# A change to a kernel

A Trainium2 kernel in Tile for eight cores. Each change is traced through the code before it is run; then its result is given, and at the end why.

## The inputs

From the reference program:

~~~python
kernel_name = 'mk_xattn_ffn_d1_seqx_r2_f4ff48'
~~~

The reference program's inputs, by name, type and shape, before any split over the cores:

~~~text
x: bfloat16 [2, 1024, 512]
ctx_768: bfloat16 [2, 2048, 384]
L0_xattn_ln1_g: bfloat16 [512]
L0_xattn_ln1_b: bfloat16 [512]
L0_xattn_ln2_g: bfloat16 [384]
L0_xattn_ln2_b: bfloat16 [384]
L0_xattn_Wq: bfloat16 [512, 512]
L0_xattn_bq: bfloat16 [512]
L0_xattn_Wk: bfloat16 [384, 512]
L0_xattn_bk: bfloat16 [512]
L0_xattn_Wv: bfloat16 [384, 512]
L0_xattn_bv: bfloat16 [512]
L0_xattn_Wo: bfloat16 [512, 512]
L0_xattn_bo: bfloat16 [512]
L0_ffn_q_node_w: bfloat16 [15, 512]
L0_ffn_q_node_b: bfloat16 [15]
L0_ffn_q_w1: bfloat16 [16, 512, 64]
L0_ffn_q_b1: bfloat16 [16, 64]
L0_ffn_q_w2: bfloat16 [16, 64, 512]
L0_ffn_q_b2: bfloat16 [16, 512]
L0_ffn_k_node_w: bfloat16 [15, 512]
L0_ffn_k_node_b: bfloat16 [15]
L0_ffn_k_w1: bfloat16 [16, 512, 64]
L0_ffn_k_b1: bfloat16 [16, 64]
L0_ffn_k_w2: bfloat16 [16, 64, 512]
L0_ffn_k_b2: bfloat16 [16, 512]
L0_ffn_v_node_w: bfloat16 [15, 512]
L0_ffn_v_node_b: bfloat16 [15]
L0_ffn_v_w1: bfloat16 [16, 512, 64]
L0_ffn_v_b1: bfloat16 [16, 64]
L0_ffn_v_w2: bfloat16 [16, 64, 512]
L0_ffn_v_b2: bfloat16 [16, 512]
~~~

## The kernel

This version passes the check below.

~~~python
import concourse.tile as tile
import concourse.bass as bass
from concourse import mybir
import numpy as np
from contextlib import ExitStack
from concourse.masks import make_identity
from concourse.kernels.custom_comms.operand import DstId, remote_transfer
from concourse.libnrt import (TRN2_NUM_CORES_PER_NODE, PhysicalAddress, get_dma_mask_from_physical,
                              logical_to_physical_core_id)
F32 = mybir.dt.float32
BF = mybir.dt.bfloat16
R = mybir.dt.float32r
H = mybir.dt.float16
AF = mybir.ActivationFunctionType
OP = mybir.AluOpType
AX = mybir.AxisListType
EPS = 1e-5
BIG = 1e30
GROUPS = [list(range(8))]
def input_shard_spec():
    return {"x": ("core_a", ("core_b", "hbm"), None), "ctx_768": ("core_a", ("core_b", "hbm"), None)}
def arm_phys(arm, rank):
    lg = arm.logical - arm.logical % 8 + rank
    lg = lg % TRN2_NUM_CORES_PER_NODE
    return logical_to_physical_core_id(lg, arm.node_id_4, trn_type="TRN2")
class Exchange:
    def __init__(self, tc, pieces):
        self.tc, self.pieces, self.held = tc, pieces, True
        self.block = tc.collective(replica_groups=GROUPS, shared_outs=[piece[0] for piece in pieces], sems=1 + len(pieces))
        self.cc = self.block.__enter__()
        self.passed = self.cc.remote_sem_update_broadcast(self.cc.sems[-1]).ins
    def send(self, which, everyone=True):
        cc = self.cc
        for arm in self.tc.SwitchCoreId([mybir.EngineType.Pool], n=4 * TRN2_NUM_CORES_PER_NODE):
            me = arm.logical % 8
            for i in which:
                out, src, targets, count = self.pieces[i]
                taken, transfers = 0, []
                for rank, dst, engines in targets(me):
                    phys = arm_phys(arm, rank)
                    free = get_dma_mask_from_physical(arm.pa.phys, phys) & ~taken
                    mask = sum([1 << e for e in range(16) if free >> e & 1][:engines])
                    assert bin(mask).count("1") == engines
                    taken |= mask
                    pa = PhysicalAddress.from_phys(phys)
                    transfers.append(remote_transfer(dst_ids=[DstId(rid=pa.rid, pnc=pa.pnc)], dma_engine_mask=mask,
                                                     remote_sem=cc.sems[i].sem, src=src, dst=dst))
                if transfers:
                    cc.remote_dma_fused(transfers)
                if not everyone and me == 0:
                    cc.wait_inc(cc.sems[i], count, acquire=[out])
        if everyone:
            for i in which:
                cc.wait_inc(cc.sems[i], self.pieces[i][3], acquire=[self.pieces[i][0]])
        if self.held:
            cc.wait_inc(cc.sems[-1], self.passed.remote_sem_inc(), acquire=[self.pieces[-1][0]])
            self.held = False
    def close(self):
        self.block.__exit__(None, None, None)
def to_mates(mine, others):
    def to(j):
        return lambda me: [(me - me % 4 + (me - j) % 4, others[j - 1], 16)]
    return [(others[j - 1], mine, to(j), 16) for j in (1, 2, 3)]
def to_first(out, src):
    return out, src, lambda me: [(0, out[:, me - 1], 8)] if me else [], 56
def routing_tree():
    tree = np.zeros((96, 96), np.float32)
    for i in range(3):
        for leaf in range(16):
            n = 0
            for lv in range(4):
                right = leaf >> (3 - lv) & 1
                tree[32 * i + n, 32 * i + leaf] = 1.0 if right else -1.0
                n = 2 * n + 1 + right
    return tree
def kernel(tc, ins, outs):
    with ExitStack() as es:
        es.enter_context(tc.manual_schedule())
        emit(tc, ins, outs, es)
def emit(tc, ins, outs, es):
    nc = tc.nc
    V, S, G, T = nc.vector, nc.scalar, nc.gpsimd, nc.tensor
    x = ins["x"]
    ctx = ins["ctx_768"]
    def W(n):
        h = ins["L0_xattn_" + n]
        return h[tuple(slice(None) for _ in h.shape)]
    def F(t, n):
        h = ins["L0_ffn_" + t + "_" + n]
        return h[tuple(slice(None) for _ in h.shape)]
    sb = es.enter_context(tc.tile_pool(name="sb", bufs=1))
    wk = es.enter_context(tc.tile_pool(name="wk", bufs=2))
    ps = es.enter_context(tc.tile_pool(name="ps", bufs=8, space=bass.MemoryType.PSUM))
    ea_cm = tc.tile_pool(name="ea", bufs=1)
    ea = ea_cm.__enter__()
    def pst(shape, dt=F32):
        return ps.tile(shape, dt, name="pb", tag="pb")
    def flat(tile3):
        return tile3[:].rearrange("p a b -> p (a b)")
    def tile_t(t):
        return slice(128 * t, 128 * t + 128)
    S.preload_act_table_set("natural_log_exp_and_others")
    rows = sb.tile([6, 512], BF, name="rows")
    V.memset(rows[:], 0.0)
    xt = sb.tile([128, 2, 512], BF, name="xt")
    cx = ea.tile([128, 4, 384], BF, name="cx")
    wqb = ea.tile([128, 4, 512], BF, name="wqb")
    wkb = ea.tile([128, 3, 512], BF, name="wkb")
    wvb = ea.tile([128, 3, 512], BF, name="wvb")
    wob = ea.tile([128, 4, 512], BF, name="wob")
    row1 = sb.tile([1, 512], BF, name="row1")
    def load_row(dst, n):
        nc.sync.dma_start(out=dst, in_=W(n).rearrange("(a d) -> a d", a=1))
    for t in range(2):
        nc.sync.dma_start(out=xt[:, t], in_=x[0][128 * t:128 * t + 128, :])
    load_row(row1[:], "ln1_g")
    nc.sync.dma_start(out=wkb[:], in_=W("Wk").rearrange("(k p) e -> p k e", p=128))
    nc.sync.dma_start(out=cx[:, 0:2], in_=ctx[0][0:256].rearrange("(t p) d -> p t d", p=128))
    nc.sync.dma_start(out=wqb[:], in_=W("Wq").rearrange("(k p) e -> p k e", p=128))
    nc.sync.dma_start(out=cx[:, 2:4], in_=ctx[0][256:512].rearrange("(t p) d -> p t d", p=128))
    for i, (n, c) in enumerate([("ln1_b", 512), ("bq", 512), ("ln2_g", 384), ("ln2_b", 384), ("bv", 512), ("bo", 512)]):
        load_row(rows[i:i + 1, 0:c], n)
    nc.sync.dma_start(out=wvb[:], in_=W("Wv").rearrange("(k p) e -> p k e", p=128))
    nc.sync.dma_start(out=wob[:], in_=W("Wo").rearrange("(k p) e -> p k e", p=128))
    idb = sb.tile([128, 128], BF, name="idb")
    make_identity(nc, idb[:])
    xho = ea.tile([128, 4, 384], H, name="xho")
    xhTo = ea.tile([128, 3, 512], H, name="xhTo")
    x1T = ea.tile([128, 2, 4, 256], BF, name="x1T")
    qT = ea.tile([128, 2, 4, 256], BF, name="qT")
    wkT = ea.tile([128, 4, 384], BF, name="wkT")
    Sc = ea.tile([128, 2, 2048], F32, name="Sc")
    uT = ea.tile([128, 2, 3, 256], H, name="uT")
    xhTm = [ea.tile([128, 3, 512], H, name="xhTm%d" % j) for j in range(3)]
    xhm = [ea.tile([128, 4, 384], H, name="xhm%d" % j) for j in range(3)]
    PT = ea.tile([128, 2, 16, 128], H, name="PT")
    Pm = ea.tile([128, 2, 2048], H, name="Pm")
    warm = sb.tile([128, 512], BF, name="warm")
    V.memset(warm[:], 0.0)
    idf = sb.tile([128, 128], F32, name="idf")
    V.tensor_copy(idf[:], idb[:])
    idh = sb.tile([128, 128], H, name="idh")
    V.tensor_copy(idh[:], idb[:])
    eps1 = sb.tile([128, 1], F32, name="eps1")
    V.memset(eps1[:], EPS * EPS)
    eps2 = sb.tile([128, 1], F32, name="eps2")
    V.memset(eps2[:], EPS)
    ones = sb.tile([1, 128], BF, name="ones")
    V.memset(ones[:], 1.0)
    nodw = sb.tile([96, 512], BF, name="nodw")
    nodb = sb.tile([1, 96], BF, name="nodb")
    b1r = sb.tile([24, 128], BF, name="b1r")
    b2m = {t: sb.tile([96, 512], BF, name="b2m" + t) for t in "qkv"}
    V.memset(nodw[:], 0.0)
    V.memset(nodb[:], 0.0)
    for t in "kvq":
        V.memset(b2m[t][:], 0.0)
    for i, t in enumerate("kvq"):
        nc.sync.dma_start(out=nodw[32 * i:32 * i + 15, :], in_=F(t, "node_w"))
        nc.sync.dma_start(out=nodb[:, 32 * i:32 * i + 15], in_=F(t, "node_b").rearrange("(a d) -> a d", a=1))
        nc.sync.dma_start(out=b1r[8 * i:8 * i + 8, :], in_=F(t, "b1").rearrange("l h -> (l h)").rearrange("(j p) -> j p", p=128))
        nc.sync.dma_start(out=b2m[t][32 * i:32 * i + 16, :], in_=F(t, "b2"))
    treef = sb.tile([96, 96], F32, name="treef")
    table = nc.inline_tensor(routing_tree())
    nc.sync.dma_start(out=treef[:], in_=table[:, :])
    w1 = {t: sb.tile([128, 4, 16, 64], BF, name="w1" + t) for t in "kvq"}
    w2 = {t: sb.tile([128, 8, 512], BF, name="w2" + t) for t in "kvq"}
    def load_w(t):
        for k in range(4):
            nc.sync.dma_start(out=w1[t][:, k], in_=F(t, "w1")[:, 128 * k:128 * k + 128, :].rearrange("l p h -> p l h"))
        nc.sync.dma_start(out=w2[t][:], in_=F(t, "w2").rearrange("l h o -> (l h) o").rearrange("(k p) o -> p k o", p=128))
    def stats(src, out_mv):
        st = wk.tile([128, 6], F32, name="st", tag="st", bufs=4)
        V.bn_stats(out=st[:], in_=src)
        V.bn_aggr(out=out_mv, in_=st[:])
    p = pst([128, 512])
    for i in range(9):
        T.matmul(p[:], warm[:, 0:128], warm[:], start=True, stop=True)
    vecb = sb.tile([128, 4, 8], BF, name="vecb")
    vecf = sb.tile([128, 4, 8], F32, name="vecf")
    g1, g2 = vecf[:, :, 0], vecf[:, :, 3]
    cmv = sb.tile([128, 4, 2], F32, name="cmv")
    crs = sb.tile([128, 4], F32, name="crs")
    cnb = sb.tile([128, 4], F32, name="cnb")
    xmv = sb.tile([128, 2, 2], F32, name="xmv")
    xr = sb.tile([128, 2], F32, name="xr")
    xn = wk.tile([128, 2, 512], F32, name="xn", tag="xn", bufs=1)
    def ctx_rstd(sl):
        S.activation(crs[:, sl], cmv[:, sl, 1], AF.Ln, bias=eps2[:])
        S.activation(crs[:, sl], crs[:, sl], AF.Exp, scale=-0.5)
    def ctx_shift(sl):
        V.scalar_tensor_tensor(cnb[:, sl], cmv[:, sl, 0], -1.0, crs[:, sl], op0=OP.mult, op1=OP.mult)
    def ctx_norm(i):
        G.tensor_scalar(xho[:, i, :], cx[:, i, :], crs[:, i:i + 1], cnb[:, i:i + 1], op0=OP.mult, op1=OP.add)
    xnb = sb.tile([128, 1], F32, name="xnb")
    for t in range(2):
        stats(xt[:, t, :], xmv[:, t, :])
    S.activation(xr[:], xmv[:, :, 1], AF.Ln, bias=eps1[:], scale=1.0 + EPS)
    S.activation(xr[:], xr[:], AF.Exp, scale=-0.5)
    V.scalar_tensor_tensor(xnb[:], xmv[:, 1, 0:1], -1.0, xr[:, 1:2], op0=OP.mult, op1=OP.mult)
    V.tensor_scalar(xn[:, 0, :], xt[:, 0, :], xmv[:, 0, 0:1], xr[:, 0:1], op0=OP.subtract, op1=OP.mult)
    S.activation(xn[:, 1, :], xt[:, 1, :], AF.Identity, scale=xr[:, 1:2], bias=xnb[:])
    for e in range(0, 4, 2):
        p = pst([128, 2, 384], BF)
        for ee in range(2):
            for k in range(3):
                T.transpose(p[:, ee, 128 * k:128 * k + 128], wkb[:, k, tile_t(e + ee)], idb[:])
        (V.tensor_copy if e == 0 else S.copy)(wkT[:, e:e + 2, :], p[:])
    pr = pst([128, 4, 16], BF)
    for k in range(4):
        T.transpose(pr[:, k, 0:1], row1[:, 128 * k:128 * k + 128], idb[0:1, 0:1])
    V.tensor_copy(vecf[:, :, 0], pr[:, :, 0])
    px = [pst([128, 2, 256]) for k in range(2)]
    px = [px[k // 2][:, k % 2] for k in range(4)]
    for t in range(2):
        for k in range(4):
            T.transpose(px[k][:, tile_t(t)], xn[:, t, tile_t(k)], idf[:])
    for K in range(4):
        S.activation(x1T[:, 0, K, :], px[K], AF.Copy, scale=g1[:, K:K + 1])
    pq = [pst([128, 256]) for e in range(4)]
    def query(h, ks):
        for k in ks:
            for e in range(4):
                T.matmul(pq[e][:], wqb[:, k, tile_t(e)], x1T[:, h, k, :], start=(h == 0 and k == 0), stop=(h == 1 and k == 3))
    query(0, (0, 1))
    for k in range(4):
        T.transpose(pr[:, k, 8:14], rows[:, 128 * k:128 * k + 128], idb[0:6, 0:6])
    query(0, (2, 3))
    def x1_lo(K):
        V.scalar_tensor_tensor(x1T[:, 1, K, :], px[K], g1[:, K:K + 1], x1T[:, 0, K, :], op0=OP.mult, op1=OP.subtract)
    cst = wk.tile([128, 4, 6], F32, name="cst", tag="cst", bufs=1)
    V.bn_stats(out=cst[:, 0], in_=cx[:, 0, :])
    V.bn_stats(out=cst[:, 1], in_=cx[:, 1, :])
    V.bn_stats(out=cst[:, 2], in_=cx[:, 2, :])
    V.bn_stats(out=cst[:, 3], in_=cx[:, 3, :])
    for i in range(4):
        V.bn_aggr(out=cmv[:, i, :], in_=cst[:, i])
    V.tensor_copy(vecf[:, :, 1:7], pr[:, :, 8:14])
    V.tensor_copy(vecb[:, :, 1:7], pr[:, :, 8:14])
    x1_lo(0)
    ctx_rstd(slice(0, 4))
    bqv = sb.tile([128, 4], F32, name="bqv")
    pbq = pst([128, 4])
    for e in range(4):
        for k in range(4):
            T.matmul(pbq[:, e:e + 1], wqb[:, k, tile_t(e)], vecb[:, k, 1:2], start=(k == 0), stop=(k == 3))
    x1_lo(1)
    ctx_shift(slice(0, 4))
    ctx_norm(1)
    for i in (0, 3):
        S.activation(xho[:, i, :], cx[:, i, :], AF.Identity, scale=crs[:, i:i + 1], bias=cnb[:, i:i + 1])
    x1_lo(2)
    x1_lo(3)
    V.tensor_scalar(xho[:, 2, :], cx[:, 2, :], crs[:, 2:3], cnb[:, 2:3], op0=OP.mult, op1=OP.add)
    V.tensor_tensor(bqv[:], pbq[:], vecf[:, :, 2], op=OP.add)
    query(1, (0, 1, 2))
    for d in range(3):
        p = pst([128, 4, 128], H)
        for i in range(4):
            T.transpose(p[:, i, :], xho[:, i, 128 * d:128 * d + 128], idh[:])
        V.tensor_copy(xhTo[:, d, :], p[:].rearrange("p a b -> p (a b)"))
        if d == 1:
            query(1, (3,))
    for e in range(4):
        S.activation(qT[:, 0, e, :], pq[e][:], AF.Identity, bias=bqv[:, e:e + 1])
    ex = Exchange(tc, to_mates(flat(xhTo), [flat(m) for m in xhTm]) + to_mates(flat(xho), [flat(m) for m in xhm]))
    ex.send(range(6))
    ex.close()
    xhT, xh = [xhTo] + xhTm, [xho] + xhm
    for e in range(4):
        V.scalar_tensor_tensor(qT[:, 1, e, :], pq[e][:], bqv[:, e:e + 1], qT[:, 0, e, :], op0=OP.add, op1=OP.subtract)
    tvp = sb.tile([128, 4, 2], BF, name="tvp")
    tv = sb.tile([128, 4], F32, name="tv")
    pv = pst([128, 4])
    for e in range(4):
        for k in range(3):
            T.matmul(pv[:, e:e + 1], wvb[:, k, tile_t(e)], vecb[:, k, 4:5], start=(k == 0), stop=(k == 2))
    V.tensor_tensor(tv[:], pv[:], vecf[:, :, 5], op=OP.add)
    V.tensor_copy(tvp[:, :, 0], tv[:])
    V.tensor_tensor(tvp[:, :, 1], tv[:], tvp[:, :, 0], op=OP.subtract)
    pu = [pst([128, 256]) for d in range(3)]
    for h, order in enumerate(([(d, e) for e in range(4) for d in range(3)], [(d, e) for d in range(3) for e in range(4)])):
        for d, e in order:
            T.matmul(pu[d][:], wkT[:, e, tile_t(d)], qT[:, h, e, :], start=(h == 0 and e == 0), stop=(h == 1 and e == 3))
    for d in range(3):
        S.activation(uT[:, 0, d, :], pu[d][:], AF.Copy, scale=g2[:, d:d + 1])
        V.scalar_tensor_tensor(uT[:, 1, d, :], pu[d][:], g2[:, d:d + 1], uT[:, 0, d, :], op0=OP.mult, op1=OP.subtract)
    for t in "kvq":
        V.memset(w1[t][0:1, 0, 0, 0:1], 0.0)
        load_w(t)
    SC1 = 512 ** -0.5
    rl = sb.tile([128, 2], F32, name="rl")
    nms = {}
    x1 = sb.tile([128, 2, 512], F32, name="x1")
    xc = sb.tile([128, 2, 512], F32, name="xc")
    def cross(t, between):
        mx = wk.tile([128, 4], F32, name="mx", tag="mx")
        for c in range(4):
            p = pst([128, 512])
            for h in range(2):
                for d in range(3):
                    T.matmul(p[:], uT[:, h, d, tile_t(t)], xhT[c][:, d, :],
                             start=(h == 0 and d == 0), stop=(h == 1 and d == 2))
            V.tensor_scalar(Sc[:, t, 512 * c:512 * c + 512], p[:], SC1, None, op0=OP.mult, op1=OP.max,
                            accum_out=mx[:, c:c + 1])
            between(c)
        nm = wk.tile([128, 1], F32, name="nm", tag="nm")
        V.tensor_reduce(nm[:], mx[:], axis=AX.X, op=OP.max, negate=True)
        nms[t] = nm
    lsum = sb.tile([128, 2, 2], F32, name="lsum")
    def soft(t):
        for h in range(2):
            S.activation(Pm[:, t, 1024 * h:1024 * h + 1024], Sc[:, t, 1024 * h:1024 * h + 1024], AF.Exp,
                         bias=nms[t][:], accum_out=lsum[:, t, h:h + 1])
    def row_scale(t):
        ls = wk.tile([128, 1], F32, name="ls", tag="ls")
        V.tensor_tensor(ls[:], lsum[:, t, 0:1], lsum[:, t, 1:2], op=OP.add)
        V.reciprocal(rl[:, t:t + 1], ls[:])
    def flip(t, h):
        p = pst([128, 8, 128], H)
        for i in range(8):
            T.transpose(p[:, i, :], Pm[:, t, 1024 * h + 128 * i:1024 * h + 128 * i + 128], idh[:])
        V.tensor_copy(PT[:, t, 8 * h:8 * h + 8, :], p[:])
    po, oTs, x1p = {}, {}, {}
    def pv_half(t, h, ds=range(3)):
        if h == 0:
            po[t] = pst([128, 3, 128])
        elif 0 in ds:
            oTs[t] = wk.tile([128, 2, 3, 128], BF, name="oT", tag="oT")
        for d in ds:
            for i in range(8 * h, 8 * h + 8):
                T.matmul(po[t][:, d, :], xh[i // 4][:, i % 4, tile_t(d)], PT[:, t, i, :],
                         start=(d == 0 and i == 0), stop=(d == 2 and i == 15))
    def pair(t):
        for d in range(3):
            S.activation(oTs[t][:, 0, d], po[t][:, d], AF.Copy, scale=g2[:, d:d + 1])
        for d in range(3):
            V.scalar_tensor_tensor(oTs[t][:, 1, d], po[t][:, d], g2[:, d:d + 1], oTs[t][:, 0, d], op0=OP.mult, op1=OP.subtract)
    pvT, vTs = {}, {}
    def value(t):
        pvT[t] = [pst([128, 2, 128]) for i in range(2)]
        vTs[t] = wk.tile([128, 2, 4, 128], BF, name="vT", tag="vT")
        for i in range(2):
            for ee in range(2):
                e = 2 * i + ee
                for h in range(2):
                    for d in range(3):
                        T.matmul(pvT[t][i][:, ee, :], wvb[:, d, tile_t(e)], oTs[t][:, h, d, :], start=(ee == 0 and h == 0 and d == 0),
                                 stop=(ee == 1 and h == 1 and d == 2))
            S.copy(vTs[t][:, 0, 2 * i:2 * i + 2], pvT[t][i][:])
            if t == 0:
                value_lo(t, i)
    def value_lo(t, i):
        e = slice(2 * i, 2 * i + 2)
        V.tensor_tensor(vTs[t][:, 1, e], pvT[t][i][:], vTs[t][:, 0, e], op=OP.subtract)
    def project(t, halves):
        if halves[0] == 0:
            x1p[t] = pst([128, 512])
        for h in halves:
            for e in range(4):
                T.matmul(x1p[t][:], vTs[t][:, h, e, :], wob[:, e, :], start=(h == 0 and e == 0), stop=(h == 1 and e == 3))
    zh = sb.tile([128, 2, 512], H, name="zh")
    zl = sb.tile([128, 2, 512], H, name="zl")
    zT = sb.tile([128, 2, 4, 256], H, name="zT")
    selT = sb.tile([96, 256], H, name="selT")
    zst = {}
    def residual(t):
        V.scalar_tensor_tensor(x1[:, t, :], x1p[t][:], rl[:, t:t + 1], xc[:, t, :], op0=OP.mult, op1=OP.add)
        mv = wk.tile([128, 2], F32, name="mv", tag="mv")
        stats(x1[:, t, :], mv[:])
        zr = wk.tile([128, 1], F32, name="zr", tag="zr")
        S.activation(zr[:], mv[:, 1:2], AF.Ln, bias=eps2[:])
        S.activation(zr[:], zr[:], AF.Exp, scale=-0.5)
        zst[t] = (mv, zr)
    def znorm(t):
        mv, zr = zst[t]
        zf = wk.tile([128, 512], F32, name="zf", tag="zf")
        nmr = wk.tile([128, 1], F32, name="nmr", tag="nmr")
        V.tensor_scalar(zh[:, t, :], x1[:, t, :], mv[:, 0:1], zr[:], op0=OP.subtract, op1=OP.mult)
        V.scalar_tensor_tensor(nmr[:], mv[:, 0:1], -1.0, zr[:], op0=OP.mult, op1=OP.mult)
        S.activation(zf[:], x1[:, t, :], AF.Identity, scale=zr[:], bias=nmr[:])
        zst[t] = zf
    def znorm_lo(t):
        V.tensor_tensor(zl[:, t, :], zst[t][:], zh[:, t, :], op=OP.subtract)
    def zflip(t, h):
        zz = (zh, zl)[h]
        p = pst([128, 4, 128], H)
        for k in range(4):
            T.transpose(p[:, k, :], zz[:, t, 128 * k:128 * k + 128], idh[:])
        (S.copy if h == 1 else V.tensor_copy)(zT[:, h, :, tile_t(t)], p[:])
    rt = {}
    def route_a(t):
        pr = pst([96, 128])
        for h in range(2):
            for k in range(4):
                T.matmul(pr[:], nwT[:, k, :], zT[:, h, k, tile_t(t)], start=(h == 0 and k == 0), stop=(h == 1 and k == 3))
        bits = wk.tile([96, 128], BF, name="bits", tag="bits")
        V.tensor_scalar(bits[:], pr[:], nb[:], 0.5, op0=OP.is_ge, op1=OP.subtract)
        rt[t] = bits
    def route_b(t):
        pl = pst([96, 128])
        T.matmul(pl[:], tree[:], rt[t][:], start=True, stop=True)
        V.tensor_scalar(selT[:, tile_t(t)], pl[:], 1.75, None, op0=OP.is_ge)
    nwT = sb.tile([128, 4, 96], BF, name="nwT")
    nb = sb.tile([96, 1], F32, name="nb")
    pf = {}
    def const_row():
        pc = pst([128, 512])
        for c in range(4):
            for h in range(2):
                T.matmul(pc[:, tile_t(c)], pcp[:, h, c:c + 1].to_broadcast([128, 128]), idb[:],
                         start=(c == 0 and h == 0), stop=(c == 3 and h == 1))
        for t in range(2):
            V.tensor_tensor(xc[:, t, :], pc[:], xt[:, t, :], op=OP.add)
    b1c = sb.tile([128, 24], F32, name="b1c")
    def nodes():
        pn = pst([128, 4, 128], BF)
        for k in range(4):
            T.transpose(pn[:, k, 0:96], nodw[:, 128 * k:128 * k + 128], idb[0:96, 0:96])
        pb = pst([128, 32], BF)
        T.transpose(pb[:, 0:24], b1r[:], idb[0:24, 0:24])
        pc = pst([96, 1])
        T.matmul(pc[:], nodb[:], ones[:, 0:1], start=True, stop=True)
        return pn, pb, pc
    def nodes_out(pn, pb, pc):
        V.tensor_copy(nwT[:], pn[:, :, 0:96])
        V.tensor_copy(b1c[:], pb[:, 0:24])
        V.tensor_scalar(nb[:], pc[:], -1.0, None, op0=OP.mult)
    pcv = sb.tile([128, 4], F32, name="pcv")
    pcp = sb.tile([128, 2, 4], BF, name="pcp")
    def between0(c):
        if c:
            return
        pv = pst([128, 4, 2])
        for c in range(4):
            for e in range(4):
                T.matmul(pv[:, c, :], wob[:, e, tile_t(c)], tvp[:, e, :], start=(c == 0 and e == 0), stop=(c == 3 and e == 3))
        V.tensor_tensor(pcv[:], pv[:, :, 0], vecf[:, :, 6], op=OP.add)
        V.tensor_tensor(pcv[:], pv[:, :, 1], pcv[:], op=OP.add)
        V.tensor_copy(pcp[:, 0], pcv[:])
        V.tensor_tensor(pcp[:, 1], pcv[:], pcp[:, 0], op=OP.subtract)
    def between1(c):
        if c == 0:
            const_row()
        elif c in (1, 2):
            flip(0, c - 1)
    cross(0, between0)
    soft(0)
    tree = sb.tile([96, 96], BF, name="tree")
    G.tensor_copy(tree[:], treef[:])
    cross(1, between1)
    soft(1)
    row_scale(0)
    pv_half(0, 0)
    pv_half(0, 1, (0, 1))
    flip(1, 0)
    pv_half(0, 1, (2,))
    flip(1, 1)
    pair(0)
    pv_half(1, 0)
    value(0)
    pv_half(1, 1)
    pair(1)
    project(0, (0, 1))
    value(1)
    residual(0)
    pn = nodes()
    value_lo(1, 0)
    value_lo(1, 1)
    znorm(0)
    project(1, (0,))
    zflip(0, 0)
    nodes_out(*pn)
    znorm_lo(0)
    project(1, (1,))
    row_scale(1)
    def up(ty, t, half):
        p = pst([128, 4, 128])
        for jj in range(4):
            for k in range(4):
                T.matmul(p[:, jj, :], w1[ty][:, k, 8 * half + 2 * jj:8 * half + 2 * jj + 2, :].rearrange("p a b -> p (a b)"),
                         zT[:, 0, k, tile_t(t)], start=(jj == 0 and k == 0), stop=(jj == 3 and k == 3))
        return p
    k0 = up("k", 0, 0)
    zflip(0, 1)
    residual(1)
    ea_cm.__exit__(None, None, None)
    la = es.enter_context(tc.tile_pool(name="la", bufs=1, reuse_waits="tile"))
    hTs = {t: la.tile([128, 8, 256], H, name="hT" + t) for t in "kvq"}
    kT = la.tile([128, 4, 256], H, name="kT")
    vv = la.tile([128, 2, 512], H, name="vv")
    q2 = la.tile([128, 4, 256], H, name="q2")
    kTm = [la.tile([128, 4, 256], H, name="kTm%d" % j) for j in range(3)]
    vm = [la.tile([128, 2, 512], H, name="vm%d" % j) for j in range(3)]
    parts = [(t, slice(256 * c, 256 * c + 256)) for t in range(2) for c in range(2)]
    ob_all = [la.tile([128, 7, 256], BF, name="oball%d" % i) for i in range(4)]
    ob = [la.tile([128, 256], BF, name="ob%d" % i) for i in range(4)]
    msk = [la.tile([128, 3, 8, 128], H, name="msk%d" % t) for t in range(2)]
    scr = es.enter_context(tc.tile_pool(name="dr", bufs=1, space=bass.MemoryType.DRAM))
    leaves = [scr.tile([2, 48, 128], H, name="leaves%d" % t) for t in range(2)]
    def spread(t):
        nc.sync.dma_start(out=leaves[t][:].rearrange("l r n -> r l n"), in_=selT[:, tile_t(t)])
        for nets in (slice(0, 1), slice(1, 3)):
            for l in range(2):
                src = leaves[t][l].rearrange("(i j) n -> i j n", i=3)[nets, 0:8].unsqueeze(0)
                nc.sync.dma_start(out=msk[t][64 * l:64 * l + 64, nets],
                                  in_=src.to_broadcast([64, nets.stop - nets.start, 8, 128]))
    def hidden(ty, t, half, p):
        i = 8 * "kvq".index(ty) + 4 * half
        if half == 0:
            for jj in range(4):
                S.activation(hTs[ty][:, jj, tile_t(t)], p[:, jj, :], AF.Relu, bias=b1c[:, i + jj:i + jj + 1])
        else:
            V.tensor_tensor(hTs[ty][:, 4:8, tile_t(t)], p[:], b1c[:, i:i + 4].unsqueeze(2).to_broadcast([128, 4, 128]), op=OP.add)
    def gate(ty, t):
        i = "kvq".index(ty)
        h = hTs[ty][:, 0:4, tile_t(t)]
        V.tensor_tensor(h, h, msk[t][:, i, 0:4], op=OP.mult)
        h = hTs[ty][:, 4:8, tile_t(t)]
        V.scalar_tensor_tensor(h, h, 0.0, msk[t][:, i, 4:8], op0=OP.max, op1=OP.mult)
    def out_t(ty, dst, t):
        p = pst([128, 4, 128])
        for o in range(4):
            T.matmul(p[:, o, :], b2m[ty][:, tile_t(o)], selT[:, tile_t(t)], start=True, stop=False)
            for j in range(8):
                T.matmul(p[:, o, :], w2[ty][:, j, tile_t(o)], hTs[ty][:, j, tile_t(t)], start=False, stop=(j == 7))
        if t == 0 or ty == "q":
            S.copy(dst[:, :, tile_t(t)], p[:])
        else:
            V.tensor_copy(dst[:, :, tile_t(t)], p[:])
    def out_v(t):
        p = pst([128, 512])
        T.matmul(p[:], selT[:, tile_t(t)], b2m["v"][:], start=True, stop=False)
        for j in range(8):
            T.matmul(p[:], hTs["v"][:, j, tile_t(t)], w2["v"][:, j, :], start=False, stop=(j == 7))
        if t == 0:
            S.copy(vv[:, t, :], p[:])
        else:
            V.tensor_copy(vv[:, t, :], p[:])
    def ups(ty, t):
        for half in range(2):
            hidden(ty, t, half, up(ty, t, half))
    k1 = up("k", 0, 1)
    route_a(0)
    hidden("k", 0, 0, k0)
    znorm(1)
    hidden("k", 0, 1, k1)
    v0 = up("v", 0, 0)
    route_b(0)
    spread(0)
    hidden("v", 0, 0, v0)
    znorm_lo(1)
    hidden("v", 0, 1, up("v", 0, 1))
    zflip(1, 0)
    ups("q", 0)
    zflip(1, 1)
    hidden("k", 1, 0, up("k", 1, 0))
    k1 = up("k", 1, 1)
    route_a(1)
    hidden("k", 1, 1, k1)
    hidden("v", 1, 0, up("v", 1, 0))
    route_b(1)
    spread(1)
    gate("k", 0)
    hidden("v", 1, 1, up("v", 1, 1))
    gate("v", 0)
    out_t("k", kT, 0)
    out_v(0)
    gate("q", 0)
    gate("k", 1)
    ups("q", 1)
    out_t("k", kT, 1)
    ex = Exchange(tc, to_mates(flat(kT), [flat(m) for m in kTm]) + to_mates(flat(vv), [flat(m) for m in vm])
                  + [to_first(ob_all[i][:], ob[i][:]) for i in range(4)])
    ex.send(range(3))
    gate("v", 1)
    out_t("q", q2, 0)
    out_v(1)
    ex.send(range(3, 6))
    gate("q", 1)
    ks, vs = [kT] + kTm, [vv] + vm
    P2 = [la.tile([128, 1024], H, name="P2%d" % t) for t in range(2)]
    PT2 = [la.tile([128, 8, 128], H, name="PT2%d" % t) for t in range(2)]
    ls2 = sb.tile([128, 2, 2], F32, name="ls2")
    r2 = sb.tile([128, 2], F32, name="r2")
    def scores(t):
        mx = wk.tile([128, 2], F32, name="mx2", tag="mx2")
        pp = []
        for c in range(2):
            p = pst([128, 2, 256])
            for r in range(2):
                for d in range(4):
                    T.matmul(p[:, r, :], q2[:, d, tile_t(t)], ks[2 * c + r][:, d, :], start=(d == 0), stop=(d == 3))
            V.tensor_reduce(mx[:, c:c + 1], p[:].rearrange("p a b -> p (a b)"), axis=AX.X, op=OP.max)
            pp.append(p)
        nm = wk.tile([128, 1], F32, name="nm2", tag="nm2")
        V.tensor_scalar(nm[:], mx[:, 0:1], mx[:, 1:2], -SC1, op0=OP.max, op1=OP.mult)
        for c in range(2):
            S.activation(P2[t][:, 512 * c:512 * c + 512], pp[c][:].rearrange("p a b -> p (a b)"), AF.Exp, bias=nm[:],
                         scale=SC1, accum_out=ls2[:, t, c:c + 1])
    def flip2(t, c):
        p = pst([128, 4, 128], H)
        for i in range(4):
            T.transpose(p[:, i, :], P2[t][:, 512 * c + 128 * i:512 * c + 128 * i + 128], idh[:])
        V.tensor_copy(PT2[t][:, 4 * c:4 * c + 4, :], p[:])
    def norm2(t):
        V.tensor_tensor(r2[:, t:t + 1], ls2[:, t, 0:1], ls2[:, t, 1:2], op=OP.add)
        V.reciprocal(r2[:, t:t + 1], r2[:, t:t + 1])
    def mix(i):
        t, cols = parts[i]
        p = pst([128, 256])
        for c in range(8):
            T.matmul(p[:], PT2[t][:, c, :], vs[c // 2][:, c % 2, cols], start=(c == 0), stop=(c == 7))
        V.scalar_tensor_tensor(ob[i][:], p[:], r2[:, t:t + 1], x1[:, t, cols], op0=OP.mult, op1=OP.add)
    scores(0)
    out_t("q", q2, 1)
    flip2(0, 0)
    flip2(0, 1)
    norm2(0)
    scores(1)
    mix(0)
    mix(1)
    flip2(1, 0)
    flip2(1, 1)
    norm2(1)
    mix(2)
    mix(3)
    for i in range(4):
        ex.send((6 + i,), everyone=False)
    ex.close()
    rank = nc.sync.partition_id()
    rows_out = outs[0][:, :, :].rearrange("b (r t p) d -> t p (b r) d", t=2, p=128)
    with tc.If(rank == 0):
        for i, (t, cols) in enumerate(parts):
            nc.sync.dma_start(out=rows_out[t][:, 0, cols], in_=ob[i][:])
            nc.sync.dma_start(out=rows_out[t][:, 1:8, cols], in_=ob_all[i][:])
~~~

## The check

Each version is built for the chip and then run in the instruction-level simulator with its race detector on. The run must end, and the outputs must be finite and agree with the reference within bounds. A version can fail by a data race, a semaphore race, a deadlock, NaN or inf, wrong values, a read of memory that it has not written, or a refusal by the build. The simulator fills memory that was never written with NaN and refuses most reads of bytes that still belong to an earlier tile. Tile gives a tile its slot at its first write; tiles of one tag take their slots in the order in which the code first writes them, while other ready work may be reordered; a deadlock over slots is found when the kernel is built.

## Change 1, to the kernel above

~~~diff
--- before.py
+++ after.py
@@ -115,9 +115,9 @@
         nc.sync.dma_start(out=xt[:, t], in_=x[0][128 * t:128 * t + 128, :])
     load_row(row1[:], "ln1_g")
     nc.sync.dma_start(out=wkb[:], in_=W("Wk").rearrange("(k p) e -> p k e", p=128))
-    nc.sync.dma_start(out=cx[:, 0:2], in_=ctx[0][0:256].rearrange("(t p) d -> p t d", p=128))
-    nc.sync.dma_start(out=wqb[:], in_=W("Wq").rearrange("(k p) e -> p k e", p=128))
-    nc.sync.dma_start(out=cx[:, 2:4], in_=ctx[0][256:512].rearrange("(t p) d -> p t d", p=128))
+    for h in range(2):
+        nc.sync.dma_start(out=wqb[:, 2 * h:2 * h + 2], in_=W("Wq")[256 * h:256 * h + 256, :].rearrange("(k p) e -> p k e", p=128))
+        nc.sync.dma_start(out=cx[:, 2 * h:2 * h + 2], in_=ctx[0][256 * h:256 * h + 256].rearrange("(t p) d -> p t d", p=128))
     for i, (n, c) in enumerate([("ln1_b", 512), ("bq", 512), ("ln2_g", 384), ("ln2_b", 384), ("bv", 512), ("bo", 512)]):
         load_row(rows[i:i + 1, 0:c], n)
     nc.sync.dma_start(out=wvb[:], in_=W("Wv").rearrange("(k p) e -> p k e", p=128))
@@ -174,7 +174,7 @@
         V.bn_stats(out=st[:], in_=src)
         V.bn_aggr(out=out_mv, in_=st[:])
     p = pst([128, 512])
-    for i in range(9):
+    for i in range(8):
         T.matmul(p[:], warm[:, 0:128], warm[:], start=True, stop=True)
     vecb = sb.tile([128, 4, 8], BF, name="vecb")
     vecf = sb.tile([128, 4, 8], F32, name="vecf")
@@ -192,29 +192,37 @@
         V.scalar_tensor_tensor(cnb[:, sl], cmv[:, sl, 0], -1.0, crs[:, sl], op0=OP.mult, op1=OP.mult)
     def ctx_norm(i):
         G.tensor_scalar(xho[:, i, :], cx[:, i, :], crs[:, i:i + 1], cnb[:, i:i + 1], op0=OP.mult, op1=OP.add)
-    xnb = sb.tile([128, 1], F32, name="xnb")
-    for t in range(2):
+    def x_stats(t):
         stats(xt[:, t, :], xmv[:, t, :])
-    S.activation(xr[:], xmv[:, :, 1], AF.Ln, bias=eps1[:], scale=1.0 + EPS)
-    S.activation(xr[:], xr[:], AF.Exp, scale=-0.5)
-    V.scalar_tensor_tensor(xnb[:], xmv[:, 1, 0:1], -1.0, xr[:, 1:2], op0=OP.mult, op1=OP.mult)
-    V.tensor_scalar(xn[:, 0, :], xt[:, 0, :], xmv[:, 0, 0:1], xr[:, 0:1], op0=OP.subtract, op1=OP.mult)
-    S.activation(xn[:, 1, :], xt[:, 1, :], AF.Identity, scale=xr[:, 1:2], bias=xnb[:])
-    for e in range(0, 4, 2):
+        S.activation(xr[:, t:t + 1], xmv[:, t, 1:2], AF.Ln, bias=eps1[:], scale=1.0 + EPS)
+        S.activation(xr[:, t:t + 1], xr[:, t:t + 1], AF.Exp, scale=-0.5)
+    def x_norm(t):
+        V.tensor_scalar(xn[:, t, :], xt[:, t, :], xmv[:, t, 0:1], xr[:, t:t + 1], op0=OP.subtract, op1=OP.mult)
+    def wk_flip(e):
         p = pst([128, 2, 384], BF)
         for ee in range(2):
             for k in range(3):
                 T.transpose(p[:, ee, 128 * k:128 * k + 128], wkb[:, k, tile_t(e + ee)], idb[:])
-        (V.tensor_copy if e == 0 else S.copy)(wkT[:, e:e + 2, :], p[:])
+        return p
+    def x_flip(t):
+        for k in range(4):
+            T.transpose(px[k][:, tile_t(t)], xn[:, t, tile_t(k)], idf[:])
     pr = pst([128, 4, 16], BF)
+    px = [pst([128, 2, 256]) for k in range(2)]
+    px = [px[k // 2][:, k % 2] for k in range(4)]
     for k in range(4):
         T.transpose(pr[:, k, 0:1], row1[:, 128 * k:128 * k + 128], idb[0:1, 0:1])
+    x_stats(0)
+    x_stats(1)
+    x_norm(0)
     V.tensor_copy(vecf[:, :, 0], pr[:, :, 0])
-    px = [pst([128, 2, 256]) for k in range(2)]
-    px = [px[k // 2][:, k % 2] for k in range(4)]
-    for t in range(2):
-        for k in range(4):
-            T.transpose(px[k][:, tile_t(t)], xn[:, t, tile_t(k)], idf[:])
+    x_norm(1)
+    pw0 = wk_flip(0)
+    x_flip(0)
+    pw1 = wk_flip(2)
+    x_flip(1)
+    V.tensor_copy(wkT[:, 0:2, :], pw0[:])
+    S.copy(wkT[:, 2:4, :], pw1[:])
     for K in range(4):
         S.activation(x1T[:, 0, K, :], px[K], AF.Copy, scale=g1[:, K:K + 1])
     pq = [pst([128, 256]) for e in range(4)]
@@ -222,45 +230,41 @@
         for k in ks:
             for e in range(4):
                 T.matmul(pq[e][:], wqb[:, k, tile_t(e)], x1T[:, h, k, :], start=(h == 0 and k == 0), stop=(h == 1 and k == 3))
-    query(0, (0, 1))
+    def x1_lo(K):
+        V.scalar_tensor_tensor(x1T[:, 1, K, :], px[K], g1[:, K:K + 1], x1T[:, 0, K, :], op0=OP.mult, op1=OP.subtract)
+    query(0, range(4))
     for k in range(4):
         T.transpose(pr[:, k, 8:14], rows[:, 128 * k:128 * k + 128], idb[0:6, 0:6])
-    query(0, (2, 3))
-    def x1_lo(K):
-        V.scalar_tensor_tensor(x1T[:, 1, K, :], px[K], g1[:, K:K + 1], x1T[:, 0, K, :], op0=OP.mult, op1=OP.subtract)
     cst = wk.tile([128, 4, 6], F32, name="cst", tag="cst", bufs=1)
-    V.bn_stats(out=cst[:, 0], in_=cx[:, 0, :])
-    V.bn_stats(out=cst[:, 1], in_=cx[:, 1, :])
-    V.bn_stats(out=cst[:, 2], in_=cx[:, 2, :])
-    V.bn_stats(out=cst[:, 3], in_=cx[:, 3, :])
+    for i in range(4):
+        if i >= 2:
+            x1_lo(i - 2)
+        V.bn_stats(out=cst[:, i], in_=cx[:, i, :])
     for i in range(4):
         V.bn_aggr(out=cmv[:, i, :], in_=cst[:, i])
+    ctx_rstd(slice(0, 4))
+    x1_lo(2)
+    ctx_shift(slice(0, 4))
+    ctx_norm(1)
+    S.activation(xho[:, 0, :], cx[:, 0, :], AF.Identity, scale=crs[:, 0:1], bias=cnb[:, 0:1])
     V.tensor_copy(vecf[:, :, 1:7], pr[:, :, 8:14])
     V.tensor_copy(vecb[:, :, 1:7], pr[:, :, 8:14])
-    x1_lo(0)
-    ctx_rstd(slice(0, 4))
+    x1_lo(3)
+    query(1, (0, 1, 2))
+    for i in (2, 3):
+        V.tensor_scalar(xho[:, i, :], cx[:, i, :], crs[:, i:i + 1], cnb[:, i:i + 1], op0=OP.mult, op1=OP.add)
     bqv = sb.tile([128, 4], F32, name="bqv")
     pbq = pst([128, 4])
     for e in range(4):
         for k in range(4):
             T.matmul(pbq[:, e:e + 1], wqb[:, k, tile_t(e)], vecb[:, k, 1:2], start=(k == 0), stop=(k == 3))
-    x1_lo(1)
-    ctx_shift(slice(0, 4))
-    ctx_norm(1)
-    for i in (0, 3):
-        S.activation(xho[:, i, :], cx[:, i, :], AF.Identity, scale=crs[:, i:i + 1], bias=cnb[:, i:i + 1])
-    x1_lo(2)
-    x1_lo(3)
-    V.tensor_scalar(xho[:, 2, :], cx[:, 2, :], crs[:, 2:3], cnb[:, 2:3], op0=OP.mult, op1=OP.add)
     V.tensor_tensor(bqv[:], pbq[:], vecf[:, :, 2], op=OP.add)
-    query(1, (0, 1, 2))
+    query(1, (3,))
     for d in range(3):
         p = pst([128, 4, 128], H)
         for i in range(4):
             T.transpose(p[:, i, :], xho[:, i, 128 * d:128 * d + 128], idh[:])
         V.tensor_copy(xhTo[:, d, :], p[:].rearrange("p a b -> p (a b)"))
-        if d == 1:
-            query(1, (3,))
     for e in range(4):
         S.activation(qT[:, 0, e, :], pq[e][:], AF.Identity, bias=bqv[:, e:e + 1])
     ex = Exchange(tc, to_mates(flat(xhTo), [flat(m) for m in xhTm]) + to_mates(flat(xho), [flat(m) for m in xhm]))
~~~

### Trace

1. Hunks in order.
 - Loads: `wqb` and `cx` each arrive in two halves, interleaved on `nc.sync`. Four DMAs replace three.
 - Warm-up: eight matmuls instead of nine into the first `pb` tile.
 - x block: `xnb` goes. `x_stats`, `x_norm`, `wk_flip` and `x_flip` are new and touch `xr`, `xn`, `px` and `wkb`. The order of first writes under tag `pb` changes.
 - Query block: `query(0, range(4))` runs whole before the `rows` transposes into `pr`. `x1_lo`, `bn_stats`, the `xho` writes, `pbq` and `query(1, ...)` are reordered.
 - The d loop no longer holds `query(1, (3,))`.

2. Loads. For h=0, `W("Wq")[0:256, :].rearrange("(k p) e -> p k e", p=128)` is [128, 2, 512], and `wqb[:, 0:2]` is [128, 2, 512]. For h=1 the rows are 256:512 and the slots 2:4. For `cx`, `ctx[0][0:256]` and `ctx[0][256:512]` fill 0:2 and 2:4 as [128, 2, 384]. Together the halves cover `wqb` k=0..3 and `cx` t=0..3, each once. Readers such as `wqb[:, k, tile_t(e)]` are later in the code, and Tile attaches their waits.

3. Warm-up. All eight matmuls have `start=True, stop=True`, and nobody reads that tile. The count carries no value.

4. Names. `x_flip` names `px`, which is assigned below its definition, but the first call `x_flip(0)` follows both assignments. By then `px` is four views: `px[0]` and `px[1]` in one bank, `px[2]` and `px[3]` in the other. `xnb` had one reader, the removed Identity activation, so no reader remains. `wk_flip` returns a [128, 2, 384] BF tile, 1536 bytes, which fits a 2 KiB bank.

5. x statistics. For t=0, `stats` writes `xmv[:, 0, :]`, then Ln and Exp write `xr[:, 0:1]`. For t=1 they write `xr[:, 1:2]`. `eps1` is set earlier by `V.memset`. `x_norm(t)` reads `xmv[:, t, 0:1]` and `xr[:, t:t + 1]`, both fp32 [128, 1] scalars of one dtype. Both halves now use (x-mean)*rstd, algebraically the same as the removed scale-and-bias form for t=1. Values hold.

6. Do the eight PSUM slots suffice? First writes run: warm p, `pr`, `pw0`, `px` tile 0, `px` tile 1, `pw1`, `pq[0]`, `pq[1]`. That makes eight. `px` is requested before `pw0`, but its slot comes at its first write in `x_flip(0)`. `pq[2]` and `pq[3]` then need released slots. Warm p is finished. `pw0` and `pw1` have their last readers, `V.tensor_copy(wkT[:, 0:2, :], pw0[:])` and `S.copy(wkT[:, 2:4, :], pw1[:])`, before `pq` in the code. Three slots can be free, and two are needed.

7. Is there a cycle if the second reuse has to be the oldest slot, that of `pr`? `pr` is still wanted: its columns 8:14 are written after `query(0, range(4))` on the same engine. A strict rotation would put `pq[3]`, the tenth first write, behind a release that comes after it, and that would hang. Tile's allocation, however, takes a slot from a pool of free ones, and the printed lines show no rotation. With `pw0` and `pw1` released, `pq[3]` does not need `pr`. The concern remains as a risk, without a line that makes it certain.

8. Next first writes. At `pbq` the live tiles are the four `pq`. The `pr` readers `V.tensor_copy(vecf[:, :, 1:7], ...)` and the `vecb` copy come before, and so does `x1_lo(3)`, the last reader of `px`. Four or more slots are free. The d loop takes three tiles with `pq` still live, after `pbq` is read by the `bqv` add. Seven at most.

9. Can the engine queues block one another? PE: `pr` row1 transposes, `wk_flip(0)`, `x_flip(0)`, `wk_flip(2)`, `x_flip(1)`, `query(0)`. VectorE: stats, `x_norm(0)`, `vecf` column 0, `x_norm(1)`, the `pw0` copy. `vecf` needs only the row1 transposes. `x_flip(1)` needs `x_norm(1)`, which is ahead of the `pw0` copy. ScalarE: the Ln/Exp pairs, the `pw1` copy, the four `x1T` writes, then `ctx_rstd`. `query(0)` waits for `x1T`, which waits for `x_flip(1)` and `vecf`. Every edge points back in the code, so there is no cycle among the data waits.

10. Second query block. In the `cst` loop, i=0 and 1 are statistics only; i=2 calls `x1_lo(0)` and i=3 calls `x1_lo(1)`. `x1_lo(2)` and `x1_lo(3)` follow. `query(1, (0, 1, 2))` comes after all four, so every `x1T[:, 1, k]` has its writer first. `query(1, (3,))` alone has `stop`. For `pq`, `start` is true only at h=0, k=0, and each `pq[e]` owns a bank, so the intervening `pr` and `pbq` writes cannot clear its bits.

11. Context chain. `ctx_rstd` writes `crs` after all `bn_aggr`; `ctx_shift` writes `cnb`; then G writes `xho` 1, S writes 0, and V writes 2 and 3. All four precede the d-loop transposes. `cnb` in `V.tensor_scalar(xho[:, i, :], ...)` is written before. `pbq` reads `vecb[:, k, 1:2]` after its copy, and `bqv` is set before `qT`.

12. PSUM collisions: S reads `px[1]` while V may run `x1_lo(0)` on the same bank. PSUM pairs of two engines within one tile are serialized by Tile per the Trainium skill's rule of guarding by bank, with the semaphores generated. The transposes into `pr` columns 8:14 have six bf16 elements starting on a 4-byte boundary, so whole words are written and column 0 is left alone. `vecf` column 0 has been copied out anyway.

13. Weighing. No unwritten read, missing writer or broken accumulation was found. The riskiest new access is the first write of `pq[3]` while `pr` is held across `query(0, range(4))`. The copies of `pw0` and `pw1` ahead of it supply free slots. The forecast is a pass, with a build-time slot deadlock as the main alternative.

Verdict before the run: it passes the check (chance of passing: 77 in 100).

### Result

The version passed the check.

## Why change 1 passed

A near version read memory that it had not written, or went out of bounds:

~~~text
concourse.bass_interp.WorkerFailure: Worker process crashed during simulation: 1 (exit code 1), 2 (exit code 1), 3 (exit code 1), 4 (exit code 1), 5 (exit code 1), 6 (exit code 1), 7 (exit code 1), 8 (exit code 1)
Worker 1 raised RuntimeError: Attempt to read data for sbuf tensor x1T_141 (id: 17) accessed memory that's uninitialized
(The other workers' errors are in this exception's `raised`, and on stderr.)
~~~

From that version to this one:

~~~diff
--- before.py
+++ after.py
@@ -236,5 +236,4 @@
     for k in range(4):
         T.transpose(pr[:, k, 8:14], rows[:, 128 * k:128 * k + 128], idb[0:6, 0:6])
-    query(1, (0, 1, 2))
     cst = wk.tile([128, 4, 6], F32, name="cst", tag="cst", bufs=1)
     for i in range(4):
@@ -252,4 +251,5 @@
     V.tensor_copy(vecb[:, :, 1:7], pr[:, :, 8:14])
     x1_lo(3)
+    query(1, (0, 1, 2))
     for i in (2, 3):
         V.tensor_scalar(xho[:, i, :], cx[:, i, :], crs[:, i:i + 1], cnb[:, i:i + 1], op0=OP.mult, op1=OP.add)
~~~

The easiest place to break is the low half of `x1T`. `query(1, (0, 1, 2))` reads `x1T[:, 1, k, :]`, and those bytes have one writer, `x1_lo(K)`. This version puts the four calls at `x1_lo(i - 2)` for i=2 and 3, then `x1_lo(2)` and `x1_lo(3)`, and only then `query(1, (0, 1, 2))`. Every k from 0 to 3 is therefore written before it is read, and `query(1, (3,))` is later still.

The near version issued `query(1, (0, 1, 2))` right after the `rows` transposes, before the `cst` loop, so before every `x1_lo`. Its message says a read of `x1T_141` met uninitialized memory. It does not name the reader; likely it is the first of those matmuls, on `x1T[:, 1, 0, :]`. Moving that one line below `x1_lo(3)` is the whole difference between the two versions.

The deciding rule comes from the code's order: Tile orders a read behind writes already traced, and a writer that stands later in the code cannot supply it. The half `x1T[:, 0]` was never at risk, since its four `S.activation` writes precede `query(0, range(4))`. The earlier kernel was protected likewise: `x1_lo(3)` stood above `query(1, (0, 1, 2))`.

On a chip. No chip run of this version is shown, and a pass in the simulator leaves that open.

The trace in hindsight. Step 10 decided it: it ran the `cst` loop, placed all four `x1_lo` calls ahead of `query(1, (0, 1, 2))`, and so closed the fault that the near version shows. Step 13 named the slot of `pq[3]` as the riskiest access instead of this order. The open doubt of step 7, a hang if `pr` had to be released for `pq[3]`, had rested on how Tile chooses slots, which the printed lines do not show; the pass settles that this build finds no such deadlock.

To carry over. When a two-part accumulation is reordered around helpers that write its operands, list each read of the second part and check that its writer stands earlier in the code, loop trip by loop trip.
